# A change to a kernel

A Trainium2 kernel in raw Bass. Each change is traced through the code before it is run; then its result is given, and at the end why.

## The inputs

From the reference program:

~~~python
kernel_name = 'mk_xattn_ffn_d2_seqx_r4_875f87'
~~~

The reference program's inputs, by name, type and shape:

~~~text
x: float32 [8, 256, 256]
ctx_1024: float32 [8, 256, 256]
mask_BxSxS2_bf0: bool [8, 256, 256]
L0_xattn_Wq: float32 [256, 256]
L0_xattn_Wk: float32 [256, 256]
L0_xattn_Wv: float32 [256, 256]
L0_xattn_Wout: float32 [256, 256]
L0_xattn_b_out: float32 [256]
L0_ffn_Wg: float32 [256, 16]
L0_ffn_bg: float32 [16]
L0_ffn_bias: float32 [16]
L0_ffn_W1: float32 [16, 256, 512]
L0_ffn_b1: float32 [16, 512]
L0_ffn_W2: float32 [16, 512, 256]
L0_ffn_b2: float32 [16, 256]
L1_xattn_Wq: float32 [256, 256]
L1_xattn_bq: float32 [256]
L1_xattn_Wk: float32 [256, 256]
L1_xattn_bk: float32 [256]
L1_xattn_Wv: float32 [256, 256]
L1_xattn_bv: float32 [256]
L1_xattn_Wo: float32 [256, 256]
L1_xattn_bo: float32 [256]
L1_ffn_ln_g: float32 [256]
L1_ffn_ln_b: float32 [256]
L1_ffn_Wr: float32 [256, 7]
L1_ffn_W1: float32 [7, 256, 1024]
L1_ffn_W3: float32 [7, 256, 1024]
L1_ffn_W2: float32 [7, 1024, 256]
L1_ffn_W1s: float32 [256, 1024]
L1_ffn_W3s: float32 [256, 1024]
L1_ffn_W2s: float32 [1024, 256]
~~~

## The kernel

This version passes the check below. Parts that the changes do not touch are left out, as marked.

~~~python
from contextlib import ExitStack, contextmanager
import numpy as np
import concourse.bass as bass
from concourse import mybir
F32 = mybir.dt.float32
F32R = mybir.dt.float32r
BF16 = mybir.dt.bfloat16
I32 = mybir.dt.int32
U32 = mybir.dt.uint32
U8 = mybir.dt.uint8
ALU = mybir.AluOpType
ACT = mybir.ActivationFunctionType
AX = mybir.AxisListType
P = 128
B, S, D = 8, 256, 256
T = B * S
NT = T // P
TPB = S // P
DC = D // P
H = 16
DK = D // H
HPC = P // DK
LN_EPS = 1e-5
PARTS = 3
STACK_Q = (0, 0, 0, 1, 1, 2)
STACK_K = (0, 1, 2, 0, 1, 0)
KS = len(STACK_Q) * DK
G = 4
KT = KS + 2 * G
NG = H // G
# ... lines 31 to 33 left out
E0, F0 = 16, 512
FC0 = F0 // P
W0 = DC * F0 + FC0 * D
NB0 = 2 * T // P + E0
# ... lines 38 to 41 left out
XT = -(-CAP // P)
# ... lines 43 to 47 left out
def signals(nc, resting):
    mine = []
    def signal(name):
        mine.append(nc.alloc_semaphore(name=name))
        return mine[-1]
    yield signal
    nc.clear_and_free_semaphores(mine)
    again = [nc.alloc_semaphore(name=s.name + "_rest", num=s.num) for s in mine]
    while resting:
        nc.release_semaphore(resting.pop())
    resting += again
def alloc(nc, ctx):
    def sb(name, shape, dt=F32):
        return ctx.enter_context(nc.sbuf_tensor(name, shape, dt))
    m = {"resting": []}
    m["xres"] = sb("xres", [P, NT, D])
    m["mv"] = sb("mv", [P, NT, 2])
    m["rstd"] = sb("rstd", [P, NT])
# ... lines 66 to 68 left out
    m["before"] = sb("before", [P, P])
    m["minus"] = sb("minus", [P, G, S], BF16)
    m["gate"] = sb("gate", [P, 2, NT])
    m["slot"] = sb("slot", [P, 2, NT], U32)
    m["slot_back"] = sb("slot_back", [P, 2, NT], U32)
    m["block_expert"] = sb("block_expert", [P, NB0], I32)
    return m
def setup_block(nc, m):
    with nc.Block() as block:
        @block.gpsimd
        def _(pool):
            pool.memset(m["ident"][:], 0.0)
            pool.memset(m["ones"][:], 1.0)
            pool.memset(m["before"][:], 1.0)
# ... lines 83 to 86 left out
            pool.affine_select(out=m["before"][:], in_=m["before"][:], compare_op=ALU.is_gt, fill=0.0,
# ... lines 88 to 99 left out
def rstd_steps_scalar(act, m, var_ready, root_ready):
    act.wait_ge(var_ready, 1)
    act.activation(m["rstd"][:], m["rstd"][:], ACT.Sqrt).then_inc(root_ready, 1)
def primed(eng, *signals):
    for s in signals:
        eng.sem_inc(s, 1)
def done(n):
# ... lines 107 to 113 stand in the diff
    ctx = ExitStack()
    with ctx:
        def sb(name, shape, dt=F32):
            return ctx.enter_context(nc.sbuf_tensor(f"{name}_{tag}", shape, dt))
        signal = ctx.enter_context(signals(nc, m["resting"]))
        def sem(name):
            return signal(f"{name}_{tag}")
        def sems(name):
            return [sem(f"{name}{j}") for j in range(2)]
# ... lines 123 to 132 stand in the diff
        stats = sb("row_stats", [P, 2, TPB, 6])
        mean_var = sb("mean_var", [P, 2, TPB, 2])
        rstd = sb("rstd", [P, 2, TPB])
# ... lines 136 to 142 stand in the diff
        x_loaded, back_loaded, rows_here = sems("x_loaded"), [sem(f"back_loaded{n}") for n in range(B)], sem("rows_here")
        var_ready, root_ready = sem("var_ready"), sem("root_ready")
        ctx_loaded = sems("ctx_loaded")
        h_ready, turned, hT_ready = sems("h_ready"), sems("turned"), sems("hT_ready")
        k_made, v_made, q_made = sems("k_made"), sems("v_made"), sems("q_made")
        k_taken, v_taken, q_taken = sems("k_taken"), sems("v_taken"), sems("q_taken")
        high_ready, parts_ready, parts_stored = sems2("high_ready"), sems2("parts_ready"), sems2("parts_stored")
        parts_free = sems("parts_free")
        if masks:
            flags = sb("flags", [P, 2, B, TPB, S], U8)
# ... lines 153 to 159 stand in the diff
        @block.sync
        def _(sp):
            def load_ctx(i, j):
                src = kv_from.rearrange("(c p) t -> p c t", p=P)
                at = src[:, :, bass.ds((2 * i + j) * S, S)]
                sp.wait_ge(v_made[j], before(i))
                sp.dma_start(cst[:, j, :, :], at).then_inc(ctx_loaded[j], 16)
# ... lines 167 to 185 stand in the diff
                        load_ctx(i + 1, j)
                    for w in kinds:
                        sp.wait_ge(parts_ready[j][w], i + 1)
                    for w in kinds:
                        for c in range(DC):
                            dst = parts_dram[w].rearrange("a (c p) t -> c p a t", p=P)[c]
                            sp.dma_start(dst[:, :, bass.ds((2 * i + j) * S, S)], parts[:, j, w, :, c]).then_inc(parts_stored[j][w], 16)
# ... lines 193 to 203 stand in the diff
                shut = masks[2]
                if x is not None:
                    pool.wait_ge(x_loaded[0], 16)
                for w in range(2):
                    pool.dma_start(flags[:, w], masks[w].rearrange("b (t p) k -> p b t k", p=P)).then_inc(flags_loaded, 16)
                pool.memset(later[:], 0.0)
                pool.drain()
# ... lines 211 to 216 left out
                for n in range(B):
                    pool.tensor_scalar(shut[:, :, n], flags[:, :, n], MASKED, None, ALU.mult)
                pool.drain()
                for n in range(B):
                    pool.tensor_tensor(shut[:, :, n], shut[:, :, n], later[:], ALU.add)
            if scatter:
                rows, to = scatter
                for c in range(2):
                    for t in range(NT):
                        pool.indirect_dma_start(to, bass.IndirectOffsetOnAxis(ap=m["slot"][:, c, t:t + 1], axis=0),
                                                rows[:, t, :], None, bounds_check=to.shape[0] - 1,
                                                oob_is_err=False).then_inc(slots_filled, 16)
                pool.wait_ge(slots_filled, 16 * 2 * NT)
            if ye is not None:
                for n in range(B):
                    for t in range(TPB):
                        for c in range(2):
                            at = m["slot_back"][:, c, n * TPB + t:n * TPB + t + 1]
                            pool.indirect_dma_start(back[:, n, t, c], None, ye, bass.IndirectOffsetOnAxis(ap=at, axis=0)).then_inc(back_loaded[n], 16)
                    if n:
                        pool.wait_ge(back_loaded[n - 1], 16 * 2 * TPB)
                        pool.sem_inc(rows_here, 1)
                pool.wait_ge(back_loaded[B - 1], 16 * 2 * TPB)
                pool.sem_inc(rows_here, 1)
        @block.vector
        def _(dve):
# ... lines 243 to 248 stand in the diff
                        dve.tensor_copy(stacks[1][KS:KT, j, g * G:(g + 1) * G, :], m["minus"][KS:KT])
            def arrive(i, j):
                n = 2 * i + j
                if ye is not None:
                    dve.wait_ge(rows_here, n + 1)
                    for c in range(2):
                        for t in range(TPB):
                            xt = tile_of(n, t)
                            dve.scalar_tensor_tensor(out=xt, in0=back[:, bass.ds(n, 1), t, c, :].rearrange("p a d -> p (a d)"),
                                                     scalar=m["gate"][:, c, bass.ds(n * TPB + t, 1)], in1=xt, op0=ALU.mult, op1=ALU.add)
# ... lines 259 to 270 left out
            def tile_of(n, t):
                return m["xres"][:, bass.ds(n * TPB + t, 1), :].rearrange("p a d -> p (a d)")
            def norm(i, j):
                dve.wait_ge(root_ready, 2 * i + j + 1)
                dve.reciprocal(rstd[:, j], rstd[:, j])
                dve.drain()
                dve.wait_ge(turned[j], before(i))
                for t in range(TPB):
                    last = dve.tensor_scalar(h[:, j, t, :], tile_of(2 * i + j, t), mean_var[:, j, t, 0:1], rstd[:, j, t:t + 1],
# ... lines 280 to 286 stand in the diff
                dve.tensor_copy(pt[:, 1], r)
                dve.drain()
                dve.tensor_tensor(pt[:, 2], r, pt[:, 1], ALU.subtract).then_inc(parts_ready[j][w], 1)
            def pair(i, more):
                for j in range(2):
                    if 0 in kinds:
                        if more or j == 0:
                            norm(*next_one(i, j))
                        if more:
                            arrive(i + 1, j)
                    if 1 in kinds:
                        split(i, j, 1)
                    if biased and 1 in kinds:
                        dve.wait_ge(v_made[j], done(i))
                        out = vals[:, bass.ds((2 * i + j) * TPB, TPB), :, :]
                        dve.tensor_tensor(out, ps[:, VB + j, :].rearrange("p (t h d) -> p t h d", t=TPB, h=H),
                                          bvb[:].rearrange("p (h d) -> p h d", h=H).unsqueeze(1).to_broadcast([P, TPB, H, DK]),
                                          ALU.add).then_inc(v_taken[j], 1)
                    if 0 in kinds:
                        split(i, j, 0)
            if 0 in kinds:
# ... lines 308 to 314 stand in the diff
        @block.scalar
        def _(act):
            primed(act, *k_taken, *q_taken, *hT_ready)
            if not biased:
                primed(act, *v_taken)
            def root(i, j):
                act.wait_ge(var_ready, 2 * i + j + 1)
                act.activation(rstd[:, j], rstd[:, j], ACT.Sqrt).then_inc(root_ready, 1)
            def take_turned(i, j):
                act.wait_ge(turned[j], done(i))
                act.wait_ge(q_made[j], before(i))
                act.activation(hT[:, j].rearrange("p c s -> p (c s)"), ps[:, TB + j, :], ACT.Copy).then_inc(hT_ready[j], 1)
            if 0 in kinds:
# ... lines 328 to 338 stand in the diff
                                              bias=bqk[:, w, c:c + 1])
                else:
# ... lines 341 to 347 stand in the diff
                        take(i, j, 1, k_made, k_taken, KB)
                        if not biased:
                            act.wait_ge(v_made[j], done(i))
                            act.activation(vals[:, bass.ds((2 * i + j) * TPB, TPB), :, :],
                                           ps[:, VB + j, :].rearrange("p (t h d) -> p t h d", t=TPB, h=H), ACT.Copy).then_inc(v_taken[j], 1)
                    if 0 in kinds:
                        take(i, j, 0, q_made, q_taken, QB)
                        if more or j == 0:
                            take_turned(*next_one(i, j))
                        if more:
                            root(i + 1, j)
            with act.Fori(0, B // 2 - 1) as i:
                pair(i, True)
            if stacks:
                for w in kinds:
                    act.wait_ge(parts_stored[0][w], 16 * DC)
                load_stack(act, stacks, 0, parts_dram, 0, stack_loaded)
            pair(B // 2 - 1, False)
            if stacks:
                act.wait_ge(stack_loaded, 16 * 2 * len(STACK_Q))
        @block.tensor
        def _(pe):
            primed(pe, *k_made, *v_made, *q_made, *turned)
            def turn(i, j):
                pe.wait_ge(h_ready[j], done(i))
                pe.wait_ge(hT_ready[j], before(i))
                for t in range(TPB):
                    for c in range(DC):
                        last = pe.transpose(ps[:, TB + j, c * S + t * P:c * S + (t + 1) * P], h[:, j, t, c * P:(c + 1) * P], m["ident"][:])
                last.then_inc(turned[j], 1)
# ... lines 378 to 395 stand in the diff
                        pe.wait_ge(hT_ready[j], done(i))
                        pe.wait_ge(q_taken[j], before(i))
                        for dh in range(DC):
                            for c in range(DC):
                                last = pe.matmul(ps[:, QB + j, dh * S:(dh + 1) * S], wq[:, c, dh * P:(dh + 1) * P], hT[:, j, c, :],
                                                 start=c == 0, stop=c == DC - 1)
                        last.then_inc(q_made[j], 1)
                        if more or j == 0:
# ... lines 404 to 413 stand in the diff
            src = parts_dram[w, part].rearrange("(h d) t -> d h t", d=DK)[:, :, bass.ds(n * S, S)]
            eng.dma_start(stacks[w][r * DK:(r + 1) * DK, j], src).then_inc(loaded, 16)
def lead(eng, signal, n):
    eng.sem_inc(signal, n)
def free(u):
    return u + 1
def ready(u, n=0):
    return u + 1 + n
def attend_block(nc, m, layer, W, shut, parts_dram, stacks, vals, fill):
    causal = shut is not None
    ctx = ExitStack()
    with ctx:
        def sb(name, shape, dt=F32):
            return ctx.enter_context(nc.sbuf_tensor(f"{name}_{layer}", shape, dt))
        signal = ctx.enter_context(signals(nc, m["resting"]))
        def sem(name):
            return signal(f"{name}_{layer}")
        def sems(name, n=2):
            return [sem(f"{name}{j}") for j in range(n)]
        RING = 2
        wo = sb("wo", [P, DC, D])
        qs, ks = stacks
# ... lines 436 to 441 left out
        v = sb("v", [P, 2, TPB, H, ROWS])
        o = sb("o", [P, 2, S])
        share = sb("share", [P, 2, TPB, G])
        on = sb("on", [P, 2, TPB, H, DK])
# ... lines 446 to 448 left out
        ps = ctx.enter_context(nc.psum_tensor(f"att_ps_{layer}", [P, 8, 512], F32))
# ... lines 450 to 460 left out
        block = ctx.enter_context(nc.Block())
        AHEAD = 2 * H
# ... lines 463 to 479 left out
        def batches(eng, batch):
            batch(0, 0, 0, True, False)
            with eng.Fori(0, B // 2 - 1) as i:
                batch(2 * i + 1, 1, i, False, False)
                batch(2 * i + 2, 0, i + 1, False, False)
            batch(B - 1, 1, B // 2 - 1, False, True)
# ... lines 486 to 488 left out
        def _(sp):
            load_stack(sp, stacks, 1, parts_dram, 1, stacks_loaded[1])
            sp.dma_start(bo[:], W["bo"].partition_broadcast(P)).then_inc(bo_loaded, 16)
            sp.dma_start(wo[:], W["Wo"].rearrange("(c p) n -> p c n", p=P)).then_inc(wo_loaded, 16)
            with sp.Fori(0, B // 2 - 1) as i:
                for j in range(2):
                    n = 2 * i + 2 + j
                    sp.wait_ge(scoredT, (n + 1) * H)
                    load_stack(sp, stacks, j, parts_dram, n, stacks_loaded[j])
        @block.gpsimd
        def _(pool):
# ... lines 500 to 511 left out
            pool.tensor_tensor(m["xres"][:], m["xres"][:], bo[:].unsqueeze(1).to_broadcast([P, NT, D]), ALU.add).then_inc(bo_joined, 1)
            zero_parts = [buf.rearrange("r d -> (r d)").rearrange("(p f) -> p f", p=P) for buf in fill]
            def clear_rows(n):
                for part in zero_parts:
                    cols = part.shape[1] // B
                    pool.dma_start(part[:, bass.ds(n * cols, cols)], zeros[:, 0:cols]).then_inc(zeros_stored, 16)
# ... lines 518 to 525 left out
            if fill:
                pool.wait_ge(zeros_stored, 16 * len(fill) * B)
        @block.vector
        def _(dve):
# ... lines 530 to 537 left out
            def tops(at):
                g = at[3]
                tp, pt = top[:, g % 2], top_parts[:, g % 2]
# ... lines 541 to 546 left out
                dve.tensor_tensor(pt[:, :, 1], tp, pt[:, :, 0], ALU.subtract).then_inc(top_ready, 1)
            def normalize(at):
                n, j, r, g = at
                dve.wait_ge(o_turned, ready(group(at)))
                sums, dst = by_query(at)[:, :, :, DK], share[:, g % 2]
# ... lines 552 to 558 left out
                dve.tensor_tensor(on[:, j, :, g * G:(g + 1) * G, :], by_query(at)[:, :, :, 0:DK],
                                  dst.unsqueeze(3).to_broadcast([P, TPB, G, DK]), ALU.mult).then_inc(normed, 1)
# ... lines 561 to 574 left out
            def batch(n, j, r, first, last):
                for g in range(NG):
                    at = (n, j, r, g)
                    more, started = not (last and g == NG - 1), not (first and g == 0)
# ... lines 579 to 602 left out
        def _(act):
            lead(act, exped, RING)
            def take(at):
# ... lines 606 to 608 left out
                act.activation(o[:, g % 2], ps[:, OB + g % 2, 0:S], ACT.Copy).then_inc(o_ready, 1)
            def take_all(n):
                act.wait_ge(all_turned, n + 1)
                act.activation(oT[:].rearrange("p c s -> p (c s)"), ps[:, XB, :], ACT.Copy).then_inc(all_taken, 1)
            def batch(n, j, r, first, last):
                for g in range(NG):
                    at = (n, j, r, g)
                    act.wait_ge(top_turned, ready(group(at)))
                    act.activation(qs[KS:KT, j, g * G:(g + 1) * G, :], ps[KS:KT, MB, 0:S].unsqueeze(1).to_broadcast([2 * G, G, S]),
                                   ACT.Copy).then_inc(row_ready, 1)
# ... lines 619 to 621 left out
                    for x in range(G):
                        act.wait_ge(scoredT, ready(n * H + g * G + x, AHEAD))
                        act.activation(probs[:, g % 2, x, 0:WIDE], ps[:, TB + x % RING, 0:WIDE], ACT.Exp, scale=DK ** -0.5).then_inc(exped, 1)
# ... lines 625 to 630 left out
        def _(pe):
# ... lines 632 to 647 left out
            def closed(n, w, t, lo, hi):
                return shut[:, w, bass.ds(n, 1), t, lo:hi].rearrange("p a k -> p (a k)")
# ... lines 650 to 656 left out
            def scoreT(at, x):
# ... lines 658 to 661 left out
                pe.wait_ge(exped, free(n * H + h))
                col = 0
                for kt in range(TPB):
# ... lines 665 to 667 left out
                    last = pe.matmul(out, ks[:, j, h, kt * P:(kt + 1) * P], qs[:, j, h, q0:S], start=True, stop=not causal)
# ... lines 669 to 671 left out
            def value(at):
# ... lines 673 to 676 left out
                pe.wait_ge(exped, ready(n * H + g * G + G - 1, RING))
# ... lines 678 to 705 left out
            def batch(n, j, r, first, last):
                for g in range(NG):
                    at = (n, j, r, g)
                    more, started = not (last and g == NG - 1), not (first and g == 0)
                    def score_next(u):
                        if more and u < NU:
# ... lines 712 to 729 left out
                if first:
                    pe.wait_ge(wo_loaded, 16)
            for u in range(NU):
                score((0, 0, 0, 0), u)
            batches(pe, batch)
            ended = (B - 1, 1, None, NG - 1)
            value(ended)
# ... lines 737 to 743 stand in the diff
            return ctx.enter_context(nc.sbuf_tensor(f"{name}_r{layer}", shape, dt))
        signal = ctx.enter_context(signals(nc, m["resting"]))
        def sem(name):
            return signal(f"{name}_r{layer}")
        def sems(name, n=2):
            return [sem(f"{name}{j}") for j in range(n)]
        capped = layer == 1
        N2 = 2 * NT
        wr = sb("wr", [P, DC, E])
        bias = sb("bias", [P, 2, E])
# ... lines 754 to 757 left out
        logits = sb("logits", [P, NT, E])
        left = sb("left", [P, NT, E])
        fall = sb("fall", [P, E])
        rise = sb("rise", [P, E])
        steps = sb("steps", [P, NT])
        upto = sb("upto", [P, E, E])
        blocks = sb("blocks", [P, NB0])
        best = sb("best", [P, 2, NT])
        key = sb("key", [P, NT, E])
        keymax = sb("keymax", [P, NT])
        pick = sb("pick", [P, 2, NT, E])
        sums = sb("sums", [P, 2, N2, E])
        work = sb("work", [P, N2, E])
        load = sb("load", [P, E])
        full = sb("full", [P, E, NT])
        nblk = sb("nblk", [P, E])
        cum = sb("cum", [P, E, E])
        last_blk = sb("last_blk", [P, E])
        base = sb("base", [P, E])
        past = sb("past", [P, NB0, E])
# ... lines 778 to 780 left out
        kept = sb("kept", [P, N2])
        slotf = sb("slotf", [P, N2])
        e2 = sb("e2", [P, NT])
        ps = ctx.enter_context(nc.psum_tensor(f"route_ps_{layer}", [P, 8, 512], F32))
        TB, LB, RB, CB = 0, 2, 3, 4
        w_loaded, const_ready = sem("w_loaded"), sem("const_ready")
# ... lines 787 to 790 left out
        gap_ready, gap_exp = sem("gap_ready"), sem("gap_exp")
        sums_ready, ranks_made = sem("sums_ready"), sem("ranks_made")
        block = ctx.enter_context(nc.Block())
        loads = 16 * 3
        @block.sync
        def _(sp):
            sp.dma_start(wr[:], a["Wr" if capped else "Wg"].rearrange("(c p) e -> p c e", p=P)).then_inc(w_loaded, 16)
# ... lines 798 to 803 stand in the diff
                return pool.iota(out, pattern=pattern, base=base, channel_multiplier=channel,
                                 allow_small_or_imprecise_dtypes=True)
            primed(pool, *kept_copy)
            small(fall[:], [[-1, E]], base=E)
            small(rise[:], [[1, E]])
            small(steps[:], [[P, NT]])
            small(blocks[:], [[1, NB0]])
            small(upto[:], [[-1, E], [1, E]])
            pool.drain()
            pool.tensor_scalar(upto[:], upto[:], 0.0, None, ALU.is_le).then_inc(const_ready, 1)
            with pool.Fori(0, B // 2) as i:
                for j in range(2):
                    pool.wait_ge(h_ready[j], done(i))
                    pool.tensor_copy(hall[:, bass.ds((2 * i + j) * TPB, TPB), :], hs[:, j]).then_inc(kept_copy[j], 1)
        @block.scalar
        def _(act):
            primed(act, *hT_ready)
            rstd_steps_scalar(act, m, var_ready, root_ready)
            with act.Fori(0, B // 2) as i:
                for j in range(2):
                    act.wait_ge(turned[j], done(i))
                    act.wait_ge(logits_made[j], before(i))
                    act.activation(hT[:, j].rearrange("p c s -> p (c s)"), ps[:, TB + j, :], ACT.Copy).then_inc(hT_ready[j], 1)
# ... lines 827 to 829 left out
        def _(pe):
            primed(pe, *turned, *logits_made)
            pe.wait_ge(w_loaded, loads)
            def turn(i, j):
                pe.wait_ge(h_ready[j], done(i))
                pe.wait_ge(hT_ready[j], before(i))
# ... lines 836 to 839 left out
            def pair(i, more):
                for j in range(2):
                    if j == 0:
                        turn(i, 1)
                    elif more:
                        turn(i + 1, 0)
                    pe.wait_ge(hT_ready[j], done(i))
                    for t in range(TPB):
                        for c in range(DC):
                            last = pe.matmul(ps[:, LB, bass.ds(((2 * i + j) * TPB + t) * E, E)], hT[:, j, c, t * P:(t + 1) * P], wr[:, c, :],
                                             start=c == 0, stop=c == DC - 1)
                    last.then_inc(logits_made[j], 1)
            turn(0, 0)
            with pe.Fori(0, B // 2 - 1) as i:
                pair(i, True)
            pair(B // 2 - 1, False)
# ... lines 856 to 858 left out
            pe.matmul(ps[:, RB, 0:N2 * E], m["before"][:], picks, start=True, stop=False, skip_group_check=True)
            pe.matmul(ps[:, RB, E:N2 * E], m["ones"][:], incl[:, 0:(N2 - 1) * E], start=False, stop=True, skip_group_check=True)
            pe.matmul(ps[:, CB, 0:E], m["ones"][:], incl[:, (N2 - 1) * E:N2 * E], start=True, stop=True).then_inc(ranks_made, 1)
        @block.vector
        def _(dve):
            primed(dve, *h_ready)
            rstd_steps_vector(dve, m, var_ready, root_ready)
            dve.wait_ge(w_loaded, loads)
# ... lines 867 to 870 left out
            with dve.Fori(0, B // 2) as i:
                for j in range(2):
                    dve.wait_ge(turned[j], before(i))
                    dve.wait_ge(kept_copy[j], before(i))
                    dst = hn if capped else hs
                    for t in range(TPB):
                        n = (2 * i + j) * TPB + t
                        last = dve.tensor_scalar(dst[:, j, t, :], m["xres"][:, bass.ds(n, 1), :].rearrange("p a d -> p (a d)"),
                                                 m["mv"][:, bass.ds(n, 1), 0], m["rstd"][:, bass.ds(n, 1)], ALU.subtract, ALU.mult)
# ... lines 880 to 885 left out
            for j in range(2):
                dve.wait_ge(logits_made[j], done(B // 2 - 1))
            made = ps[:, LB, 0:NT * E].rearrange("p (t e) -> p t e", t=NT)
# ... lines 889 to 959 left out
def experts0_block(nc, m, a, xe, ye):
    ctx = ExitStack()
    with ctx:
        def sb(name, shape, dt=F32):
            return ctx.enter_context(nc.sbuf_tensor(f"{name}_e0", shape, dt))
        signal = ctx.enter_context(signals(nc, m["resting"]))
# ... lines 966 to 969 left out
        RING = 4
# ... lines 971 to 977 left out
        ps = ctx.enter_context(nc.psum_tensor("e0_ps", [P, 8, 512], F32))
        XB, HB, YB = 0, 2, 4
        b_loaded = sem("b_loaded")
        w_loaded, x_loaded, y_stored = sems("w_loaded", RING), sems("x_loaded", RING), sems("y_stored", RING)
# ... lines 982 to 992 left out
        def _(sp):
            sp.dma_start(b1[:], a["b1"]).then_inc(b_loaded, 16)
            sp.dma_start(b2[:].rearrange("p e d -> p (e d)"), a["b2"].rearrange("e d -> (e d)").partition_broadcast(P)).then_inc(b_loaded, 16)
            with sp.Fori(0, NB0 // RING) as i:
                for j in range(RING):
# ... lines 998 to 1000 left out
                    sp.dma_start(x[:, j], xe[bass.ds(n * P, P), :]).then_inc(x_loaded[j], 16)
                    sp.wait_ge(y_made, free(n))
                    sp.dma_start(w[:, j], a["W_0"][bass.ds(e, 1)].rearrange("a p f -> p (a f)")).then_inc(w_loaded[j], 16)
        @block.gpsimd
        def _(pool):
            lead(pool, y_free, RING)
            def store(i, j):
                n = RING * i + j
                pool.wait_ge(y_ready, ready(n, 2))
                pool.dma_start(ye[bass.ds(n * P, P), :], y[:, j]).then_inc(y_stored[j], 16)
# ... lines 1011 to 1025 left out
        def _(act):
# ... lines 1027 to 1039 left out
        def _(dve):
# ... lines 1041 to 1066 left out
        def _(pe):
# ... lines 1068 to 1077 left out
            def first(i, j):
                n = RING * i + j
                pe.wait_ge(w_loaded[j], 16 * (i + 1))
# ... lines 1081 to 1106 left out
def experts1_block(nc, m, a, hall, xe, ye, out):
    ctx = ExitStack()
    with ctx:
        def sb(name, shape, dt=F32):
            return ctx.enter_context(nc.sbuf_tensor(f"{name}_e1", shape, dt))
        signal = ctx.enter_context(signals(nc, m["resting"]))
# ... lines 1113 to 1128 left out
        ps = ctx.enter_context(nc.psum_tensor("e1_ps", [P, 8, 512], F32))
        AB, BB, YB, XB = 0, 2, 4, 7
        assert XT == 6
        w_loaded = sems("w_loaded")
# ... lines 1133 to 1173 left out
        def _(sp):
            def load(n, c, row):
                sp.wait_ge(w_cut, free(n + c))
                sp.dma_start(w[:, c % 2], chunks[bass.ds(row, 1)].rearrange("a p n -> p (a n)")).then_inc(w_loaded[c % 2], 16)
            load(0, 0, 0)
            for half in range(2):
                t, row = XT + half * THEN.count // 2, E1 * CAP + THEN.first_row[half]
                sp.dma_start(xe[row:row + XT // 2 * P, :].rearrange("(n p) d -> p n d", p=P),
                             hall[:, t:t + XT // 2]).then_inc(shared_stored, 16)
            def body(lot, row, following, previous):
# ... lines 1184 to 1187 left out
                if lot is START:
                    sp.wait_ge(shared_stored, 32)
                    sp.wait_ge(slots_filled, 16 * 2 * NT)
                if lot not in (THEN, LAST_LOT):
                    sp.wait_ge(x_turned, (v + 1) * ROUNDS + 1)
                    sp.dma_start(x[:], xe[bass.ds(v * CAP, XT * P), :].rearrange("(n p) d -> p n d", p=P)).then_inc(x_loaded, 16)
# ... lines 1194 to 1196 left out
            dst = out.rearrange("(n p) d -> p n d", p=P)
            done_tiles = LAST_LOT.tiles[0]
            sp.wait_ge(joined, 1)
            sp.dma_start(dst[:, 0:done_tiles], m["xres"][:, 0:done_tiles]).then_inc(out_stored, 16)
            sp.wait_ge(joined, 2)
            sp.dma_start(dst[:, done_tiles:NT], m["xres"][:, done_tiles:NT]).then_inc(out_stored, 16)
            sp.wait_ge(out_stored, 32)
        @block.gpsimd
        def _(pool):
# ... lines 1206 to 1211 left out
            with pool.Fori(0, E1) as e:
                for taken in y_taken:
                    pool.wait_ge(taken, done(e + 1))
                full = (XT - 1) * P
                pool.dma_start(ye[bass.ds(e * CAP, full), :].rearrange("(n p) d -> p n d", p=P), y[:, 0:XT - 1]).then_inc(y_stored, 16)
                pool.dma_start(ye[bass.ds(e * CAP + full, LAST), :], y[0:LAST, XT - 1]).then_inc(y_stored, 16)
                pool.wait_ge(y_stored, 32 * (e + 1))
                pool.sem_inc(y_free, 1)
            for t in range(NT):
                for c in range(2):
                    pool.indirect_dma_start(back[:, t, c], None, ye,
                                            bass.IndirectOffsetOnAxis(ap=m["slot_back"][:, c, t:t + 1], axis=0)).then_inc(back_loaded, 16)
        @block.scalar
        def _(act):
            primed(act, y_taken[0])
            def weights_high(n, c):
                act.wait_ge(w_loaded[c % 2], 16 * ((n + c - c % 2) // 2 + 1) if isinstance(n, int) else 16 * (n // 2 + c // 2 + 1))
                act.wait_ge(second_done, (n + c) * 2 + 2)
                act.activation(wp[:, c % 2, 0], w[:, c % 2], ACT.Copy).then_inc(w_high, 1)
            weights_high(0, 0)
            def rows_high(lot, half):
                act.wait_ge(x_staged, ready(lot.v * ROUNDS + staged_by(lot, half), 1))
                act.activation(xT[:, 0, :, halves(lot, half)], staged[:, :, halves(lot, half)], ACT.Copy).then_inc(x_high, 1)
# ... lines 1235 to 1241 left out
            def body(lot, row, following, previous):
                v = lot.v
                for u in range(UN):
# ... lines 1245 to 1250 left out
                    act.activation(hidp[:, u % 2, 0, 0:n], hid[:, u % 2, 0:n], ACT.Copy).then_inc(hid_high, 1)
# ... lines 1252 to 1262 left out
                else:
                    act.wait_ge(y_free, before(v - 1))
# ... lines 1265 to 1267 left out
        def _(dve):
# ... lines 1269 to 1293 left out
            def finish(lot):
# ... lines 1295 to 1301 left out
                else:
                    dve.wait_ge(second_done, ready(v * UN + UN - 1, 4))
                    dve.wait_ge(y_free, before(v - 1))
# ... lines 1305 to 1312 left out
            def body(lot, row, following, previous):
                v = lot.v
                for u in range(UN):
# ... lines 1316 to 1333 left out
                    else:
                        if u == 0:
                            dve.wait_ge(back_loaded, 16 * 2 * NT)
# ... lines 1337 to 1347 left out
        def _(pe):
# ... lines 1349 to 1351 left out
            def turn(lot, r):
                if lot in (START, LAST_LOT):
                    src = hall[:, lot.tiles[0]:lot.tiles[0] + lot.count]
# ... lines 1355 to 1377 left out
            def second(lot, u):
                v, c, half = lot.v, u // 2, u % 2
                pe.wait_ge(hid_cut, ready(v * UN + u))
                if u == 0:
                    for taken in y_taken:
                        pe.wait_ge(taken, before(v))
# ... lines 1384 to 1394 left out
            def body(lot, row, following, previous):
                for u in range(UN):
# ... lines 1397 to 1399 left out
                    elif previous:
# ... lines 1401 to 1406 left out
def two_layers(nc, a, out, stop=99):
    with ExitStack() as ctx:
        m = alloc(nc, ctx)
        xe0 = nc.dram_tensor("rows0", (ROWS0, D), F32, kind="Internal").ap()
        xe1 = nc.dram_tensor("rows1", (ROWS1, D), F32, kind="Internal").ap()
        ye0 = nc.dram_tensor("done0", (ROWS0, D), F32, kind="Internal").ap()
        ye1 = nc.dram_tensor("done1", (E1 * CAP, D), F32, kind="Internal").ap()
        W = [{n: a[f"{n}_{layer}"] for n in ("Wq", "Wk", "Wv", "Wo", "bq", "bk", "bv", "bo") if f"{n}_{layer}" in a} for layer in range(2)]
        parts = [nc.dram_tensor(f"parts_{layer}", (2, PARTS, D, T), BF16, kind="Internal").ap() for layer in range(2)]
        setup_block(nc, m)
        stack_shape = [KT, 2, H, S]
        with nc.sbuf_tensor("vals_0", [P, NT, H, DK], F32) as vals, nc.sbuf_tensor("qs_0", stack_shape, BF16) as qs, \
                nc.sbuf_tensor("ks_0", stack_shape, BF16) as ks, nc.sbuf_tensor("shut", [P, 2, B, TPB, S], BF16) as shut:
            if stop > 1:
                project_block(nc, m, 0, W[0], parts[0], q_from=(a["x"], None), kv_from=a["ctxT"], vals=vals, stacks=(qs, ks),
                              masks=(a["mask"], a["maskT"], shut))
# ... lines 1423 to 1435 stand in the diff
            with nc.sbuf_tensor("hall_1", [P, NT, D], F32) as hall:
                route_block(nc, m, 1, E1, a, hall)
                experts1_block(nc, m, a, hall, xe1, ye1, out)
        if stop < 8:
            store_block(nc, m, out)
def store_block(nc, m, out):
    with ExitStack() as ctx:
        out_stored = ctx.enter_context(signals(nc, m["resting"]))("out_stored")
        block = ctx.enter_context(nc.Block())
        @block.sync
        def _(sp):
            sp.dma_start(out.rearrange("(n p) d -> p n d", p=P), m["xres"][:]).then_inc(out_stored, 16)
            sp.wait_ge(out_stored, 16)
def lay_out(i):
    c = np.ascontiguousarray
    mask = i["mask_BxSxS2_bf0"]
    a = {
        "x": i["x"].reshape(T, D),
        "ctxT": c(i["ctx_1024"].reshape(T, D).T),
# ... lines 1455 to 1458 left out
        "Wq_1": i["L1_xattn_Wq"], "Wk_1": i["L1_xattn_Wk"], "Wv_1": i["L1_xattn_Wv"], "Wo_1": i["L1_xattn_Wo"],
        "bq_1": i["L1_xattn_bq"], "bk_1": i["L1_xattn_bk"], "bv_1": i["L1_xattn_bv"], "bo_1": i["L1_xattn_bo"],
        "Wg": i["L0_ffn_Wg"], "bg": i["L0_ffn_bg"], "bias": i["L0_ffn_bias"],
        "W_0": c(np.concatenate([
            i["L0_ffn_W1"].reshape(E0, DC, P, F0).transpose(0, 2, 1, 3).reshape(E0, P, DC * F0),
            i["L0_ffn_W2"].reshape(E0, FC0, P, D).transpose(0, 2, 1, 3).reshape(E0, P, FC0 * D)], axis=2)),
        "b1": c(i["L0_ffn_b1"].reshape(E0, FC0, P).transpose(2, 0, 1)),
# ... lines 1466 to 1472 left out
def kernel(**inputs):
# ... lines 1474 to 1477 left out
    args = {k: nc.dram_tensor(f"in_{k}", v.shape, mybir.dt.from_np(v.dtype), kind="ExternalInput").ap() for k, v in arrays.items()}
# ... lines 1479 to 1481 left out
    return r.results[0]["out"].reshape(B, S, D)
~~~

## The check

Each version is built for the chip and then run in the instruction-level simulator with its race detector on. The run must end, and the outputs must be finite and agree with the reference within bounds. A version can fail by a data race, a semaphore race, a deadlock, NaN or inf, wrong values, a read of memory that it has not written, or a refusal by the build. The simulator fills memory that was never written with NaN and refuses most reads of bytes that still belong to an earlier tile.

## Change 1, to the kernel above

~~~diff
--- before.py
+++ after.py
@@ -107,7 +107,7 @@
     return n + 2
 def before(n):
     return n + 1
-def project_block(nc, m, layer, W, parts_dram, q_from=None, kv_from=None, vals=None, stacks=None, scatter=None, masks=None):
+def project_block(nc, m, layer, W, parts_dram, q_from=None, kv_from=None, vals=None, stacks=None, scatter=None, masks=None, early=None, k_stored=None):
     x, ye = q_from or (None, None)
     kinds = ([1] if kv_from is not None else []) + ([0] if q_from else [])
     tag = f"{layer}" if len(kinds) == 2 else f"{layer}{'qk'[kinds[0]]}"
@@ -123,10 +123,13 @@
         def sems2(name):
             return [[sem(f"{name}{j}{w}") for w in range(2)] for j in range(2)]
         biased = "bq" in W
-        wq, wk, wv = (sb(n, [P, DC, D]) for n in ("wq", "wk", "wv"))
-        bqk = sb("bqk", [P, 2, DC])
-        bvb = sb("bvb", [P, D])
-        cst = sb("cst", [P, 2, DC, S])
+        if early:
+            (wk, wv, bqk, bvb, context), early_loaded, k_parts = early
+        else:
+            wq, wk, wv = (sb(n, [P, DC, D]) for n in ("wq", "wk", "wv"))
+            bqk = sb("bqk", [P, 2, DC])
+            bvb = sb("bvb", [P, D])
+            cst = sb("cst", [P, 2, DC, S])
         h = sb("h", [P, 2, TPB, D])
         if ye is not None:
             back = sb("back", [P, B, TPB, 2, D])
@@ -136,7 +139,8 @@
         hT = sb("hT", [P, 2, DC, S])
         full = sb("full", [P, 2, 2, DC, S])
         rest = sb("rest", [P, 2, 2, DC, S])
-        parts = sb("cut", [P, 2, 2, PARTS, DC, S], BF16)
+        if not early:
+            parts = sb("cut", [P, 2, 2, PARTS, DC, S], BF16)
         ps = ctx.enter_context(nc.psum_tensor(f"proj_ps_{tag}", [P, 8, 512], F32))
         KB, VB, TB, QB = 0, 2, 4, 6
         w_loaded = sem("w_loaded")
@@ -153,7 +157,16 @@
             later = sb("later", [P, 2, TPB, S], BF16)
         slots_filled, stack_loaded, flags_loaded = sem("slots_filled"), sem("stack_loaded"), sem("flags_loaded")
         block = ctx.enter_context(nc.Block())
-        matrices = ([(wk, "Wk"), (wv, "Wv")] if 1 in kinds else []) + ([(wq, "Wq")] if 0 in kinds else [])
+        def cut(i, j, w):
+            if early:
+                return k_parts[:, bass.ds(2 * i + j, 1)].rearrange("p n a c s -> p (n a) c s")
+            return parts[:, j, w]
+        def context_of(i, j, c, lo, hi):
+            if early:
+                return context[:, 2 * i + j, c, lo:hi]
+            return cst[:, j, c, lo:hi]
+        EARLY = 16 * (4 + B)
+        matrices = [] if early else ([(wk, "Wk"), (wv, "Wv")] if 1 in kinds else []) + ([(wq, "Wq")] if 0 in kinds else [])
         weights = 16 * (len(matrices) + (3 if biased else 0))
         def next_one(i, j):
             return (i, 1) if j == 0 else (i + 1, 0)
@@ -167,19 +180,27 @@
             def load_x(part):
                 tiles = (slice(0, 2 * TPB), slice(2 * TPB, NT))[part]
                 sp.dma_start(m["xres"][:, tiles], x.rearrange("(n p) d -> p n d", p=P)[:, tiles]).then_inc(x_loaded[part], 16)
-            if 1 in kinds:
+            if 1 in kinds and not early:
                 load_ctx(0, 0)
             for q, (dst, name) in enumerate(matrices):
                 sp.dma_start(dst[:], W[name].rearrange("(c p) n -> p c n", p=P)).then_inc(w_loaded, 16)
                 if x is not None and q == 0:
                     load_x(0)
-            if biased:
+            if biased and not early:
                 for w, name in enumerate(("bq", "bk")):
                     sp.dma_start(bqk[:, w, :], W[name].rearrange("(c p) -> p c", p=P), allow_slow_non_contiguous=True).then_inc(w_loaded, 16)
                 sp.dma_start(bvb[:], W["bv"].partition_broadcast(P)).then_inc(w_loaded, 16)
             if x is not None:
                 load_x(1)
             primed(sp, *parts_free)
+            if k_stored and not early:
+                sp.wait_ge(k_stored, 16 * DC * B)
+            def keep_pair(i, more):
+                for j in range(2):
+                    sp.wait_ge(parts_ready[j][1], done(i))
+                    for c in range(DC):
+                        dst = parts_dram[1].rearrange("a (c p) t -> c p a t", p=P)[c]
+                        sp.dma_start(dst[:, :, bass.ds((2 * i + j) * S, S)], cut(i, j, 1)[:, :, c]).then_inc(k_stored, 16)
             def pair(i, more):
                 for j in range(2):
                     if more and 1 in kinds:
@@ -193,11 +214,15 @@
                     for w in kinds:
                         sp.wait_ge(parts_stored[j][w], 16 * DC * (i + 1))
                     sp.sem_inc(parts_free[j], 1)
-            if 1 in kinds:
-                load_ctx(0, 1)
-            with sp.Fori(0, B // 2 - 1) as i:
-                pair(i, True)
-            pair(B // 2 - 1, False)
+            if early:
+                with sp.Fori(0, B // 2) as i:
+                    keep_pair(i, True)
+            else:
+                if 1 in kinds:
+                    load_ctx(0, 1)
+                with sp.Fori(0, B // 2 - 1) as i:
+                    pair(i, True)
+                pair(B // 2 - 1, False)
         @block.gpsimd
         def _(pool):
             if masks:
@@ -243,6 +268,8 @@
             primed(dve, *h_ready)
             if biased:
                 primed(dve, *v_taken)
+            if early:
+                primed(dve, parts_ready[0][1], parts_ready[1][1])
             if stacks:
                 for j in range(2):
                     for g in range(NG):
@@ -280,7 +307,7 @@
                                              ALU.subtract, ALU.mult)
                 last.then_inc(h_ready[j], 1)
             def split(i, j, w):
-                f, r, pt = full[:, j, w], rest[:, j, w], parts[:, j, w]
+                f, r, pt = full[:, j, w], rest[:, j, w], cut(i, j, w)
                 dve.wait_ge(high_ready[j][w], i + 1)
                 dve.tensor_tensor(r, f, pt[:, 0], ALU.subtract)
                 dve.drain()
@@ -308,7 +335,10 @@
                 arrive(0, 0)
                 arrive(0, 1)
                 norm(0, 0)
-            dve.wait_ge(w_loaded, weights)
+            if early:
+                dve.wait_ge(early_loaded, EARLY)
+            else:
+                dve.wait_ge(w_loaded, weights)
             with dve.Fori(0, B // 2 - 1) as i:
                 pair(i, True)
             pair(B // 2 - 1, False)
@@ -328,11 +358,13 @@
                 root(0, 0)
                 root(0, 1)
                 take_turned(0, 0)
-            if biased:
+            if early:
+                act.wait_ge(early_loaded, EARLY)
+            elif biased:
                 act.wait_ge(w_loaded, weights)
             def take(i, j, w, made, taken, bank):
                 act.wait_ge(made[j], done(i))
-                act.wait_ge(parts_free[j], before(i))
+                act.wait_ge(parts_ready[j][1] if early else parts_free[j], before(i))
                 if biased:
                     for c in range(DC):
                         last = act.activation(full[:, j, w, c, :], ps[:, bank + j, c * S:(c + 1) * S], ACT.Identity,
@@ -341,7 +373,7 @@
                     last = act.activation(full[:, j, w].rearrange("p c s -> p (c s)"), ps[:, bank + j, :], ACT.Copy)
                 last.then_inc(taken[j], 1)
                 act.drain()
-                act.activation(parts[:, j, w, 0], full[:, j, w], ACT.Copy).then_inc(high_ready[j][w], 1)
+                act.activation(cut(i, j, w)[:, 0], full[:, j, w], ACT.Copy).then_inc(high_ready[j][w], 1)
             def pair(i, more):
                 for j in range(2):
                     if 1 in kinds:
@@ -378,18 +410,19 @@
             def pair(i, more):
                 for j in range(2):
                     if 1 in kinds:
-                        pe.wait_ge(ctx_loaded[j], 16 * (i + 1))
+                        if not early:
+                            pe.wait_ge(ctx_loaded[j], 16 * (i + 1))
                         pe.wait_ge(k_taken[j], before(i))
                         for dh in range(DC):
                             for c in range(DC):
-                                last = pe.matmul(ps[:, KB + j, dh * S:(dh + 1) * S], wk[:, c, dh * P:(dh + 1) * P], cst[:, j, c, :],
+                                last = pe.matmul(ps[:, KB + j, dh * S:(dh + 1) * S], wk[:, c, dh * P:(dh + 1) * P], context_of(i, j, c, 0, S),
                                                  start=c == 0, stop=c == DC - 1)
                         last.then_inc(k_made[j], 1)
                     if 1 in kinds:
                         pe.wait_ge(v_taken[j], before(i))
                         for t in range(TPB):
                             for c in range(DC):
-                                last = pe.matmul(ps[:, VB + j, t * D:(t + 1) * D], cst[:, j, c, t * P:(t + 1) * P], wv[:, c, :],
+                                last = pe.matmul(ps[:, VB + j, t * D:(t + 1) * D], context_of(i, j, c, t * P, (t + 1) * P), wv[:, c, :],
                                                  start=c == 0, stop=c == DC - 1)
                         last.then_inc(v_made[j], 1)
                     if 0 in kinds:
@@ -404,10 +437,15 @@
                             turn(*next_one(i, j))
             if 0 in kinds:
                 turn(0, 0)
-            pe.wait_ge(w_loaded, weights)
-            with pe.Fori(0, B // 2 - 1) as i:
-                pair(i, True)
-            pair(B // 2 - 1, False)
+            if early:
+                pe.wait_ge(early_loaded, EARLY)
+                for i in range(B // 2):
+                    pair(i, False)
+            else:
+                pe.wait_ge(w_loaded, weights)
+                with pe.Fori(0, B // 2 - 1) as i:
+                    pair(i, True)
+                pair(B // 2 - 1, False)
 def load_stack(eng, stacks, j, parts_dram, n, loaded):
     for w in range(2):
         for r, part in enumerate((STACK_Q, STACK_K)[w]):
@@ -737,7 +775,7 @@
             turn_o(ended)
             turn_all(B - 1, 1)
             project(B - 1)
-def route_block(nc, m, layer, E, a, hall):
+def route_block(nc, m, layer, E, a, hall, early=None):
     ctx = ExitStack()
     with ctx:
         def sb(name, shape, dt=F32):
@@ -798,6 +836,14 @@
             for x, name in enumerate(("ln_g", "ln_b") if capped else ("bg", "bias")):
                 dst = lng if capped else bias
                 sp.dma_start(dst[:, x, :], a[name].partition_broadcast(P)).then_inc(w_loaded, 16)
+            if early:
+                (wk, wv, bqk, bvb, context), early_loaded, _ = early
+                sp.dma_start(wk[:], a["Wk_1"].rearrange("(c p) n -> p c n", p=P)).then_inc(early_loaded, 16)
+                sp.dma_start(wv[:], a["Wv_1"].rearrange("(c p) n -> p c n", p=P)).then_inc(early_loaded, 16)
+                sp.dma_start(bqk[:, 1, :], a["bk_1"].rearrange("(c p) -> p c", p=P), allow_slow_non_contiguous=True).then_inc(early_loaded, 16)
+                sp.dma_start(bvb[:], a["bv_1"].partition_broadcast(P)).then_inc(early_loaded, 16)
+                for n in range(B):
+                    sp.dma_start(context[:, n], a["ctxT"].rearrange("(c p) t -> p c t", p=P)[:, :, n * S:(n + 1) * S]).then_inc(early_loaded, 16)
         @block.gpsimd
         def _(pool):
             def small(out, pattern, base=0, channel=0):
@@ -1423,13 +1469,18 @@
             if stop > 2:
                 attend_block(nc, m, 0, W[0], shut, parts[0], (qs, ks), vals, (xe0, xe1))
         if stop > 3:
-            with nc.sbuf_tensor("vals_1", [P, NT, H, DK], F32) as vals:
-                with nc.sbuf_tensor("hall_0", [P, NT, D], F32) as hall:
-                    route_block(nc, m, 0, E0, a, hall)
-                    project_block(nc, m, 1, W[1], parts[1], kv_from=a["ctxT"], vals=vals, scatter=(hall, xe0))
-                experts0_block(nc, m, a, xe0, ye0)
+            with nc.sbuf_tensor("vals_1", [P, NT, H, DK], F32) as vals, signals(nc, m["resting"]) as signal:
+                early_loaded, k_stored = signal("early_loaded"), signal("k_stored")
+                with nc.sbuf_tensor("k_parts", [P, B, PARTS, DC, S], BF16) as k_parts:
+                    with nc.sbuf_tensor("hall_0", [P, NT, D], F32) as hall, ExitStack() as kept:
+                        early = ([kept.enter_context(nc.sbuf_tensor(f"{name}_early", shape, F32)) for name, shape in (
+                            ("wk", [P, DC, D]), ("wv", [P, DC, D]), ("bqk", [P, 2, DC]), ("bvb", [P, D]), ("context", [P, B, DC, S]))],
+                            early_loaded, k_parts)
+                        route_block(nc, m, 0, E0, a, hall, early)
+                        project_block(nc, m, 1, W[1], parts[1], kv_from=a["ctxT"], vals=vals, scatter=(hall, xe0), early=early, k_stored=k_stored)
+                    experts0_block(nc, m, a, xe0, ye0)
                 with nc.sbuf_tensor("qs_1", stack_shape, BF16) as qs, nc.sbuf_tensor("ks_1", stack_shape, BF16) as ks:
-                    project_block(nc, m, 1, W[1], parts[1], q_from=(None, ye0), stacks=(qs, ks))
+                    project_block(nc, m, 1, W[1], parts[1], q_from=(None, ye0), stacks=(qs, ks), k_stored=k_stored)
                     if stop > 5:
                         attend_block(nc, m, 1, W[1], None, parts[1], (qs, ks), vals, ())
         if stop > 6:
~~~

### Trace

1. Hunks in order.
- `project_block` gains `early`, `k_stored`. Under `early` the names wk, wv, bqk, bvb, context and `k_parts` come from the caller; wq, cst and `parts` are not made.
- `cut` and `context_of` choose the buffers; `EARLY = 16 * (4 + B)`; `matrices` becomes empty.
- SP: no context or bias loads under `early`; a wait on `k_stored` in the later call; `keep_pair` stores the K parts.
- DVE primes `parts_ready[0][1]` and `parts_ready[1][1]`; DVE, ACT and PE wait on `early_loaded`.
- ACT `take` waits on `parts_ready` in place of `parts_free`; PE unrolls its loop.
- `route_block` issues the early loads on SP.
- `two_layers` opens an outer `signals` for `early_loaded` and `k_stored`, plus `k_parts` and five early tensors.

2. Names under `early`. kinds is [1], since only `kv_from` is given. `wq` appears in `matrices`, which is `[]`, and in PE code under `if 0 in kinds`. `cst` is reached through `load_ctx` and `context_of`; the first is not called and the second returns early. `parts` is read in SP's `pair`, which is not called, and in `cut`, which returns first. No printed line reaches an unbound name.

3. Early load count. Route 0 issues wk, wv, `bqk[:, 1, :]`, bvb and eight contexts: 12 DMAs, 192. `EARLY` is 16 * 12 = 192. PE, ACT and DVE each wait for the full count before the first read. Only `bqk[:, 1]` is filled; is `bqk[:, 0]` read? `take` runs with w=1 only, so no. `context[:, n]` takes columns n*S to (n+1)*S, and PE reads `context[:, 2*i + j]` with a Python i, the index 2*i + j running 0 to 7. Names and bytes agree.

4. `parts_ready` handshake. DVE primes to 1 and `split` adds 1 per pair. ACT waits before(0)=1 on the first trip, before(1)=2 on the second, which is split(0) complete, and 4 on the last (i=3). So `full[:, j, 1]` is overwritten only after DVE's last use. SP waits done(i): 2, 3, up to 5; the final value is 1+4=5. That closes without a hang. Each trip writes its own slot 2*i+j of `k_parts`, so no slot is reused and `parts_free` is not needed there.

5. Shapes. `k_parts[:, ds, ...]` is [P,1,3,2,256], folded to [P,3,2,256]; `[:, 0]` gives [P,2,256], matching `full[:, j, w]`. The store source `[:, :, c]` is [P,3,256], matching the destination [p,a,S]. The partition dimension stays first. Engines and memories are legal.

6. `k_stored` count: 8 slots times 2 chunks times 16 = 256, and the wait is 16*DC*B = 256. In the later project block ACT reads `parts_dram[1]` through `load_stack` after waiting only for `parts_stored[0][0]`. Is K in DRAM by then? SP waits for `k_stored` at 256 before it issues any Q store, and ACT waits for those Q stores. The chain orders the read.

7. Reuse of `k_parts`. It is freed after experts0, and qs_1 and ks_1 (16 KiB each) follow vals_1; stack-like placement puts ks_1's first 8 KiB on bytes 16 to 24 KiB of `k_parts`. DVE copies `m["minus"]` into `stacks[1]` at once, with no `k_stored` wait on DVE. Can the stores still be reading? The Trainium skill's DMA page states that within one queue of an engine, when a later descriptor completes, an earlier one has finished reading. The SP weight loads of experts0 span 128 partitions, as the stores do, and PE waits on `w_loaded[j]` for them. On that rule the reads are over. Whether the race detector grants it is not shown, so this stays a possible data race.

8. Space. Early tensors: 2+2+1+16 KiB and 16 bytes, about 21 KiB; `k_parts` 24 KiB; vals 16, hall 16, xres 16. That is about 93 KiB, and the printed route and project buffers are of the order of 30 KiB. Experts0 carries the extra 24 KiB; its rings are partly left out, but W0 is 8 KiB per slot, 32 KiB for four. No shortage is visible.

9. The outer `signals`. On exit the manager runs `nc.clear_and_free_semaphores(mine)`, takes its numbers again as `_rest`, releases everything already in `resting`, then adds its own. In the code before, each printed use around the two layers encloses one `nc.Block()`. So a cleared number rests through one whole later block before release. What does the new nesting do to that?

10. Run the exits at the end of layer 1 attention. `attend_block` closes: its Block ends, its semaphores are cleared, project_q's numbers are released, and `resting` holds attend's numbers. The next semaphore action is the outer exit: `early_loaded` and `k_stored` are cleared, then `while resting: nc.release_semaphore(resting.pop())` frees attend's numbers. No Block stands between their clear and their release. `route_block` for layer 1 allocates next.

11. Does route 1 receive those numbers? With lowest-free allocation: the outer pair takes low numbers, route 0 the next ones, project_k higher ones, experts0 the low ones again, project_q those above, attend_1 the low ones. Route 1 then takes the lowest free, which attend_1 has just cleared. A last-freed-first pool lands on them too. Only an allocator that favours long-free numbers avoids it, and its order is not printed.

12. Is a clear ordered with the next user? In route 1, DVE does `primed(dve, *h_ready)`, PE `primed(pe, *turned, *logits_made)`, ACT `primed(act, *hT_ready)` at once. The skill's overview says engines run in parallel and synchronise only through semaphores. No printed wait puts these increments after the clear. A clear that lands late wipes a prime, or an increment meets an unordered clear. The `resting` list exists to keep such numbers apart, and the outer exit empties it one block too soon.

13. Weighing. Counts, shapes, names and the handshake close. Two suspicions remain: `k_parts` reuse, which the read-completion rule covers, and the early release of attend_1's numbers, which no printed line orders. The second ranks above the first. The forecast is a semaphore race at the entry of layer 1's route block, with a pass left open if clears carry their own barrier or the allocator picks other numbers.

Verdict before the run: it fails with a semaphore race (chance of passing: 36 in 100).

### Result

The version passed the check. It also gave the right result on a Trainium2 chip.

## Why change 1 passed

A near version failed with a data race:

~~~text
RaceCondition: Single-core race (core 0)
WRITE(full_1k) without proper synchronization with prior op READ(full_1k) which is DVE instruction #518, but this WRITE is only synchronized with DVE instructions through #517.
Prior Instruction I-3533 : DVE TensorTensor out=[dt.float32@rest_1k_set+512:[[2048, 128], [1, 512]]] in=[dt.float32@full_1k_set+512:[[2048, 128], [1, 512]], dt.bfloat16@k_parts_set:R[DVE_tmp_3540][[12288, 128], [1, 512]]] op=AluOpType.subtract 
[cut]
~~~

From that version to this one:

~~~diff
--- before.py
+++ after.py
@@ -198,5 +198,5 @@
             def keep_pair(i, more):
                 for j in range(2):
-                    sp.wait_ge(parts_ready[j][1], i + 1)
+                    sp.wait_ge(parts_ready[j][1], done(i))
                     for c in range(DC):
                         dst = parts_dram[1].rearrange("a (c p) t -> c p a t", p=P)[c]
@@ -269,4 +269,6 @@
             if biased:
                 primed(dve, *v_taken)
+            if early:
+                primed(dve, parts_ready[0][1], parts_ready[1][1])
             if stacks:
                 for j in range(2):
@@ -363,6 +365,5 @@
             def take(i, j, w, made, taken, bank):
                 act.wait_ge(made[j], done(i))
-                if not early:
-                    act.wait_ge(parts_free[j], before(i))
+                act.wait_ge(parts_ready[j][1] if early else parts_free[j], before(i))
                 if biased:
                     for c in range(DC):
~~~

The easiest place to break is the reuse of `full[:, j, 1]`. Under `early` nothing raises `parts_free` per trip, and each trip of ACT's `take` overwrites the slice of `full` that DVE's `split` reads in `dve.tensor_tensor(r, f, pt[:, 0], ALU.subtract)`. Separate `k_parts` slots protect the parts, not `full`.

The line that keeps it right is `act.wait_ge(parts_ready[j][1] if early else parts_free[j], before(i))`. DVE primes the semaphore to 1 and the last subtract of each `split` adds 1. So trip 0 asks for 1, trip 1 asks for 2 (split 0 complete), and trip 3 asks for 4. SP's `done(i)` allows for the prime: 2 to 5, against a final value of 5.

The near version had only `if not early:` before the wait on `parts_free[j]`, so nothing ordered ACT's write after DVE's read. Its message names that: WRITE(full_1k) is synchronized with DVE only through #517, while #518 is the subtract reading `full_1k_set+512` with `k_parts_set`. The writing instruction is cut from the message; it is likely the bias activation in `take`. The message names the pair that lacked an order, and the deciding rule is on a skill page: engines run in parallel and synchronise only through semaphores.

The trace in hindsight. Steps 11 to 13 went wrong; steps 9 and 10 read the printed code rightly. Step 10 says "No Block stands between their clear and their release" and step 12 that "No printed wait puts these increments after the clear". It was assumed that a clear is unordered with the next user and that route 1 gets those very numbers; neither was established. The early release is real in the printed code, and the passing version has it, but the check found no race there. Why it is harmless is not shown: the builder's clear and allocator are not printed. What the printed code did show is that `resting` proves caution, not a race, so step 13 ranked an unproved suspicion first.

Step 4 was right, and closes the near version's fault with correct counts. Step 7 left `k_parts` reuse open; no race was reported. Its read-completion rule holds within one queue of one engine, and it names PE's wait, whereas the `minus` copies are on DVE; any link to DVE is not quoted. Step 6's count of 256 holds.

To carry over. When a change drops a buffer's free signal because its output now has one slot per trip, check the intermediate buffers that the same signal guarded, and recount every wait on a semaphore that is newly primed.
